# A change to a kernel

A Trainium2 kernel in raw Bass. Each change is traced through the code before it is run; then its result is given, and at the end why.

## The inputs

From the reference program:

~~~python
kernel_name = 'mk_cond_seq_d1_seqx_r4_0988b1'
~~~

The reference program's inputs, by name, type and shape:

~~~text
x: float32 [8, 512, 256]
itok_B_6_14: int32 [8]
L0_cond_ln_g: float32 [256]
L0_cond_ln_b: float32 [256]
L0_cond_subj_emb: float32 [32, 64]
L0_cond_hyp_w1: float32 [64, 128]
L0_cond_hyp_b1: float32 [128]
L0_cond_hyp_w2: float32 [128, 128]
L0_cond_hyp_b2: float32 [128]
L0_cond_sty_w1: float32 [128, 64]
L0_cond_sty_b1: float32 [64]
L0_cond_sty_w2: float32 [64, 512]
L0_cond_sty_b2: float32 [512]
L0_cond_router_w: float32 [256, 8]
L0_cond_exp_w1: float32 [8, 256, 1024]
L0_cond_exp_b1: float32 [8, 1024]
L0_cond_exp_w2: float32 [8, 1024, 256]
L0_cond_exp_b2: float32 [8, 256]
~~~

## The kernel

This version passes the check below. Parts that the changes do not touch are left out, as marked.

~~~python
from contextlib import ExitStack
import concourse.bass as bass
from concourse import mybir
F32 = mybir.dt.float32
F16 = mybir.dt.float16
I32 = mybir.dt.int32
ALU = mybir.AluOpType
ACT = mybir.ActivationFunctionType
AX_X = mybir.AxisListType.X
P = 128
B, T, D = 8, 512, 256
E, FF = 8, 1024
NSUBJ, SE, SH = 32, 64, 128
N = B * T
KD = D // P
FC = FF // P
JB = T // P
NJ = N // P
BP = 5
PARTS = ((0, BP * JB), (BP * JB, NJ))
NBLK = E * NJ
NH = NBLK // P
TILES = (2 * N + E * (P - 1)) // P
ROWS = N + P + 8
HROW = D + E
WSCALE = 64.0
LN_EPS, T_EPS = 1e-5, 1e-8
UNIT = 2 * FF
UNITS = 2 * E
CHUNK = 512
NSLOT = 8
NHG = 5
NQ = UNIT // CHUNK
FIRST = [(0, 0), (0, 2), (0, 1), (0, 3), (1, 0), (1, 1), (1, 2), (1, 3)]
CHUNKS = 2 * E * (UNIT // CHUNK)
V_LNG, V_LNB, V_HB1, V_HB2, V_SB1, V_SB2, VEC = 64, 66, 68, 69, 70, 71, 75
# ... lines 37 to 40 left out
P_RW = P_SW2 + 2 * D
P_SUBJ = P_RW + KD * E
P_END = P_SUBJ + SE
C_ID, C_SLOT, C_NEGT, C_SLOTCOL, C_Q, C_DJ, C_DESC, C_TOK2, C_T1024 = 0, 128, 256, 328, 400, 401, 405, 413, 415
C_KEY = C_T1024 + 72
C_LAST = C_KEY + E
C_EPS = C_LAST + NH * E
C_END = C_EPS + 2
def moe_kernel(nc, x, ids, exp_w1, exp_w2, exp_b2, params, consts, consts16, out):
    h_dram = nc.dram_tensor("h_rows", (ROWS, HROW), F32).ap()
# ... lines 51 to 56 left out
    with ExitStack() as ctx:
        def sb(name, shape, dt=F32):
            return ctx.enter_context(nc.sbuf_tensor(name, shape, dt))
        def sem(name):
            return ctx.enter_context(nc.semaphore(name))
# ... lines 62 to 66 left out
        BT = JB * D
        xs = [whi32[:, R0 + b * BT:R0 + (b + 1) * BT] for b in range(B)]
        hT = [whi32[:, R0 + (B + b) * BT:R0 + (B + b + 1) * BT] for b in range(6)]
        hrow = [wlo32[:, R0 + b * BT:R0 + (b + 1) * BT] for b in range(B)]
# ... lines 71 to 78 left out
        par_ = sb("par", [P, P_END])
# ... lines 80 to 97 left out
        g2 = sb("g2", [P, KD])
        bns = sb("bns", [P, B * JB, 6])
        mv = sb("mv", [P, B * JB, 2])
        lnv = sb("lnv", [P, 2, B * JB])
        tns = sb("tns", [P, B * KD, 6])
        tmv = sb("tmv", [P, B * KD, 2])
        tnv = sb("tnv", [P, 8, B * KD])
        hA = sb("hA", [P, B * KD])
        hB = sb("hB", [P, B * KD])
# ... lines 107 to 123 left out
        held_gp = sb("held_gp", [1, 2])
        held_ve = sb("held_ve", [1, 1])
        banks = [ctx.enter_context(nc.psum_tensor(f"bank{i}", [P, 512], F32)) for i in range(8)]
        bk_T = banks[0:6]
        bk_back = (banks[7], banks[5])
        bk_log = (banks[6], banks[4])
        bk_small = banks[4]
        bk_warm = (banks[6], banks[0])
        bk_cnt = banks[1]
        bk_pre = banks[2]
        bk_col = banks[3]
# ... lines 135 to 138 left out
        ident = cst[:, C_ID:C_ID + P]
# ... lines 140 to 159 left out
        s_nrm, s_xn, s_tr, s_mc, s_h2 = (sem("token_norm_ready"), sem("x_normalised"), sem("x_transposed"),
                                         sem("modulation_ready"), sem("h_modulated"))
        s_back, s_log, s_hrow, s_hst = sem("h_rows_transposed"), sem("logits_done"), sem("h_rows_copied"), sem("h_rows_stored")
        s_v, s_gp = sem("vector_chain"), sem("combine_chain")
# ... lines 164 to 187 left out
        def chunk_at(i):
            return FIRST[i] if i < len(FIRST) else (i // NQ, i % NQ)
        def chunks_of(t):
            if t < 3:
                return range(4 + 2 * t, 6 + 2 * t)
            return range(7 + t, min(8 + t, CHUNKS))
        def store_gates(engine, b):
            engine.dma_start(comb_v[b], comb[:, b * JB * E:(b + 1) * JB * E].rearrange("p (j e) -> p j e", e=E)).then_inc(s_combst, 16)
        block = ctx.enter_context(nc.Block())
        @block.sync
        def _(sp_):
            def load_x(b):
                sp_.dma_start(xs[b], x_v[b]).then_inc(s_x[b], 16)
            for b in range(2):
                load_x(b)
            sp_.dma_start(par_[:, :], params).then_inc(s_par, 16)
            for b in range(2, B):
                load_x(b)
            sp_.dma_start(c16[:, :], consts16).then_inc(s_cst16, 16)
            for b in range(B):
                sp_.dma_start(out_v[b], x_v[b]).then_inc(s_init, 16)
            sp_.dma_start(b2row[:, :], exp_b2.rearrange("e d -> (e d)").partition_broadcast(P)).then_inc(s_b2, 16)
            for b in range(B):
                sp_.wait_ge(s_hrow, 2 * b + 2)
                sp_.dma_start(h_v[b], hrow[b].rearrange("p (j d) -> p j d", j=JB)).then_inc(s_hst, 16)
            sp_.wait_ge(s_comb, 1)
            for b in range(BP):
                store_gates(sp_, b)
            sp_.wait_ge(s_ord, 1)
            order = expert_numbers(sp_, nei[0:1, 2, :])
            def load_chunk(i):
                u, q = chunk_at(i)
                e = order[u // 2]
                if u % 2 == 0:
                    src = w1_v[bass.ds(e, 1)][:, :, q // 2:q // 2 + 1, q % 2 * CHUNK:(q % 2 + 1) * CHUNK]
                else:
                    src = w2_v[bass.ds(e, 1)][:, :, 2 * q:2 * q + 2, :]
                src = src.rearrange("a p k f -> (a p) k f")
                sp_.dma_start(stage[:, i % NSLOT, :].rearrange("p (a n) -> p a n", a=src.shape[1]), src).then_inc(s_w[i % NSLOT], 16)
            for i in range(4):
                load_chunk(i)
            for i in range(4, 8):
                if i % 2 == 0:
                    sp_.wait_ge(s_gh[i // 2 - 2], 16)
                load_chunk(i)
            for i in range(8, CHUNKS):
                sp_.wait_ge(s_wlo, i - 3)
                load_chunk(i)
        @block.gpsimd
        def _(gp):
            gp.memset(zero[:, :], 0.0).then_inc(s_zero, 1)
            def normalise(b):
                gp.wait_ge(s_nrm, b // 2 + 1)
                for j in range(JB):
                    at = b * JB + j
                    ins = gp.tensor_scalar(xs[b][:, j * D:(j + 1) * D], xs[b][:, j * D:(j + 1) * D],
                                           mv[:, at, 0:1], lnv[:, 1, at:at + 1], ALU.subtract, ALU.mult)
                ins.then_inc(s_xn, 1)
            for b in range(B):
                normalise(b)
# ... lines 248 to 271 left out
            def gather(t):
                gp.wait_ge(s_tok, t + 1)
                if t >= NHG:
                    gp.wait_ge(s_gate, t - NHG + 1)
                carry(t, 0)
                gp.indirect_dma_start(out=hg[:, t % NHG, :], out_offset=None, in_=h_dram,
                                      in_offset=bass.IndirectOffsetOnAxis(ap=tok[:, t:t + 1], axis=0)).then_inc(s_gh[t % NHG], 16)
            def scatter(t):
# ... lines 280 to 283 left out
                gp.indirect_dma_start(out=out, out_offset=bass.IndirectOffsetOnAxis(ap=tok[:, t:t + 1], axis=0),
                                      in_=yout[:, t % 2, :], in_offset=None, compute_op=ALU.add).then_inc(s_sc, 16)
            gp.wait_ge(s_zero, 1)
            gp.wait_ge(s_hst, 16 * B)
            gp.wait_ge(s_spare, 16 * 4)
            gp.wait_ge(s_combst, 16 * B)
            for t in range(4):
                gather(t)
            gp.wait_ge(s_init, 16 * B)
            for t in range(TILES + 2):
                if t >= 2:
                    scatter(t - 2)
                if t + 4 < TILES:
                    gather(t + 4)
            gp.wait_ge(s_sc, 16 * TILES)
        @block.scalar
        def _(act):
# ... lines 301 to 309 left out
            S = nc.scalar.activation
            def deviation(i):
                act.wait_ge(s_lnv, i + 1)
                at = slice(2 * i * JB, (2 * i + 2) * JB)
                S(lnv[:, 0, at], mv[:, at, 1], ACT.Sqrt, bias=cst[:, C_EPS:C_EPS + 1]).then_inc(s_sd, 1)
            def time_deviation(i):
                act.wait_ge(s_tst, i + 1)
                for k in range(KD):
                    at = slice(2 * i * KD + k, (2 * i + 2) * KD, KD)
                    ins = S(tnv[:, 7, at], tmv[:, at, 1], ACT.Sqrt, bias=cst[:, C_EPS + 1:C_EPS + 2], scale=g2[:, k:k + 1])
                ins.then_inc(s_tsd, 1)
# ... lines 321 to 328 left out
            act.wait_ge(s_sty_pe, 4)
            S(sT[0:SH // 2, 3, :], bk_small[0:SH // 2, 3 * B:4 * B], ACT.Relu, bias=vcol[0:SH // 2, V_SB1:V_SB1 + 1]).then_inc(s_sty_a, 1)
            deviation(0)
            act.wait_ge(s_sty_pe, 5)
            for c in range(4):
                dst = (gam, bet)[c // 2][:, :].rearrange("p (b k) -> p k b", k=KD)[:, c % 2, :]
                S(dst, bk_small[:, (4 + c) * B:(5 + c) * B], ACT.Identity, bias=vcol[:, V_SB2 + c:V_SB2 + c + 1]).then_inc(s_sty_a, 1)
            deviation(1)
            act.wait_ge(s_sty_v, 1)
            S(sp[:, 1, :], sp[:, 0, :], ACT.Exp).then_inc(s_exp1, 1)
            act.wait_ge(s_u1, 1)
            S(sp[:, 3, :], sp[:, 2, :], ACT.Ln).then_inc(s_ln1, 1)
            deviation(2)
            def modulate(b):
                act.wait_ge(s_tr, b + 1)
                act.wait_ge(s_mc, b // 2 + 1)
                for k in range(KD):
                    at = b * KD + k
                    ins = S(hT[b][:, k * T:(k + 1) * T], bk_T[b % 3 * KD + k][:, :], ACT.Identity, bias=hB[:, at:at + 1], scale=hA[:, at:at + 1])
                ins.then_inc(s_h2, 1)
            def half_rows(b, g):
                act.wait_ge(s_back, 2 * b + g + 1)
                S(hrow[b][:, g * 512:(g + 1) * 512], bk_back[g if b >= 3 else 0][:, :], ACT.Copy).then_inc(s_hrow, 1)
            def router_exp(part, j0, j1):
                act.wait_ge(s_d, part + 1)
                S(ex[:, j0 * E:j1 * E], d1[:, j0 * E:j1 * E], ACT.Exp).then_inc(s_exp, 1)
            act.wait_ge(s_g2, 1)
            for b in range(0, B, 2):
                time_deviation(b // 2)
                modulate(b)
                modulate(b + 1)
                half_rows(b // 2, 0)
                if b == 0:
                    deviation(3)
                half_rows(b // 2, 1)
            router_exp(0, *PARTS[0])
            for b in range(4, 6):
                for g in range(2):
# ... lines 367 to 414 left out
        def _(pe):
            MM = nc.tensor.matmul
            zero16 = zero[:, :].bitcast(F16)
            def warm(n, bank=0):
                for _ in range(n):
                    MM(bk_warm[bank][:, 256:512], zero16[:, 0:P], zero16[:, 0:256], start=True, stop=True)
            def transposes(b):
                pe.wait_ge(s_xn, b + 1)
                if b >= 3:
                    pe.wait_ge(s_h2, b - 2)
                for k in range(KD):
                    for j in range(JB):
                        ins = nc.tensor.transpose(bk_T[b % 3 * KD + k][:, j * P:(j + 1) * P], xs[b][:, j * D + k * P:j * D + (k + 1) * P], ident)
                ins.then_inc(s_tr, 1)
            def logits(b):
                pe.wait_ge(s_h2, b + 1)
                for j in range(JB):
                    for k in range(KD):
                        at = (b * JB + j) * E
                        ins = MM(bk_log[b // BP][:, at:at + E], hT[b][:, k * T + j * P:k * T + (j + 1) * P], rw[:, k * E:(k + 1) * E],
                                 start=(k == 0), stop=(k == KD - 1))
                ins.then_inc(s_log, 1)
            def back(b, g):
                if b < 3:
                    if b + g > 0:
                        pe.wait_ge(s_hrow, 2 * b + g)
                elif b == 3:
                    if g == 0:
                        pe.wait_ge(s_hrow, 6)
                    else:
                        pe.wait_ge(s_h2, 6)
                else:
                    pe.wait_ge(s_hrow, 2 * b + g - 1)
                for j in range(2 * g, 2 * g + 2):
                    for k in range(KD):
                        at = (j % 2) * D + k * P
                        ins = nc.tensor.transpose(bk_back[g if b >= 3 else 0][:, at:at + P], hT[b][:, k * T + j * P:k * T + (j + 1) * P], ident)
                ins.then_inc(s_back, 1)
            pe.wait_ge(s_zero, 1)
            warm(24)
# ... lines 455 to 470 left out
            ins.then_inc(s_sty_pe, 1)
            warm(18)
            pe.wait_ge(s_cst, 16)
            transposes(0)
            warm(8)
            transposes(1)
            warm(8)
            pe.wait_ge(s_sty_a, 8)
            transposes(2)
            warm(44)
            transposes(3)
            back(0, 0)
            transposes(4)
            logits(0)
            back(0, 1)
            logits(1)
            transposes(5)
            back(1, 0)
            transposes(6)
            logits(2)
            back(1, 1)
            transposes(7)
            logits(3)
            back(2, 0)
            logits(4)
            back(2, 1)
            logits(5)
            back(3, 0)
            logits(6)
            logits(7)
            back(3, 1)
            for b in range(4, B):
                for g in range(2):
                    back(b, g)
            pe.wait_ge(s_cst16, 16)
            pe.wait_ge(s_sel, 2)
            MM(bk_cnt[:, 0:NBLK], ones16, selh[:, :], start=True, stop=True).then_inc(s_cnt, 1)
            pe.wait_ge(s_perm, 1)
            for h in range(NH):
                ins = MM(bk_col[:, h:h + 1], selp[:, 1 + h * P:1 + (h + 1) * P], ones16[:, 0:1], start=True, stop=True)
            ins.then_inc(s_ccol, 1)
# ... lines 512 to 522 left out
            def slot_table(t, par):
                pe.wait_ge(s_step, t + 1)
                if t > 0:
                    pe.wait_ge(s_tok, t)
                for h in range(NH):
                    ins = MM(bk_tab[:, 0:P + 2], step16[:, par, h, :], table[:, h, :], start=(h == 0), stop=(h == NH - 1))
                ins.then_inc(s_tab, 1)
            def tile_transpose(t):
                pe.wait_ge(s_gh[t % NHG], 16 * (t // NHG + 1))
                for k in range(KD):
                    ins = nc.tensor.transpose(bk_g[:, k * P:(k + 1) * P], hg[:, t % NHG, k * P:(k + 1) * P], ident)
                ins.then_inc(s_gt, 1)
            def products(half, t, e, ty, e_y):
                yhalf = 1 - half
                if t is not None:
                    par = t % 2
                    if half == 0:
                        pe.wait_ge(s_lo, t + 1)
                    if t == 0:
                        pe.wait_ge(s_wlo, 2 + 2 * half)
                    elif t % 8 == 0 and half == 0 and t < 8 * E:
                        pe.wait_ge(s_wlo, NQ * (t // 4 + 1))
                    if t > 0:
                        pe.wait_ge(s_relu, 2 * t + half - 1)
                if ty is not None:
                    par_y = ty % 2
                    pe.wait_ge(s_split, 2 * ty + yhalf + 1)
                    if ty == 0:
                        pe.wait_ge(s_wlo, NQ + 2 + 2 * yhalf)
                    elif ty % 8 == 0 and yhalf == 0 and ty < 8 * E:
                        pe.wait_ge(s_wlo, NQ * (ty // 4 + 2))
                for i in range(4):
                    lhs, rhs = {}, {}
                    if t is not None:
                        c = 4 * half + i
                        lhs = {(w, k): weights(w, e, k * FF + c * P, P) for w in range(2) for k in range(KD)}
                    if ty is not None:
                        c = 4 * yhalf + i
                        rhs = {w: weights(w, e_y, UNIT + c * D, D) for w in range(2)}
                    if not isinstance(e, int):
                        for a in lhs.values():
                            pe.lower_ap(a, for_matmul_weights=True)
                    if not isinstance(e_y, int):
                        for a in rhs.values():
                            pe.lower_ap(a)
                    if t is not None:
                        o = bk_hid[half][:, i * P:(i + 1) * P]
                        n = 0
                        for w, halves in ((0, (hThi, hTlo)), (1, (hThi,))):
                            for k in range(KD):
                                for h in halves:
                                    hid_ins = MM(o, lhs[w, k], h[:, par, k * P:(k + 1) * P], start=(n == 0), stop=(n == 3 * KD - 1))
                                    n += 1
                    if ty is not None:
                        c = 4 * yhalf + i
                        n = 3 * c
                        for h, ws in ((hidhi, (0, 1)), (hidlo, (0,))):
                            for w in ws:
                                y_ins = MM(bk_y[par_y][:, 0:D], h[:, par_y, c * P:(c + 1) * P], rhs[w], start=(n == 0), stop=(n == 3 * FC - 1))
                                n += 1
                if t is not None:
                    hid_ins.then_inc(s_hm, 1)
                if ty is not None:
                    y_ins.then_inc(s_ym, 1)
            slot_table(0, 0)
            slot_table(1, 1)
            slot_table(2, 0)
            slot_table(3, 1)
            warm(20, 1)
            tile_transpose(0)
            es = [0] * 10
            for t in range(TILES + 1):
                def tile(u):
                    return u if 0 <= u < TILES else None
# ... lines 597 to 601 left out
                products(0, tile(t), e0, tile(t - 2), e2)
                if t + 1 < TILES:
                    tile_transpose(t + 1)
                if t + 4 < TILES:
                    slot_table(t + 4, t % 2)
                products(1, tile(t), e0, tile(t - 1), e1)
            products(0, None, 0, TILES - 1, es[TILES % 8 + 1])
        @block.vector
        def _(ve):
            links = [0]
            def mark(ins):
                links[0] += 1
                ins.then_inc(s_v, 1)
                return links[0]
            def link(ins):
                ve.wait_ge(s_v, mark(ins))
            V = nc.vector
# ... lines 619 to 630 left out
            def stats(b, j0=0, j1=JB):
                if j0 == 0:
                    ve.wait_ge(s_x[b], 16)
                for j in range(j0, j1):
                    ins = V.bn_stats(bns[:, b * JB + j, :], xs[b][:, j * D:(j + 1) * D])
                return mark(ins)
            def moments(i, done):
                ve.wait_ge(s_v, done)
                ve.memset(held_ve[:, :], 0.0)
                for at in range(2 * i * JB, (2 * i + 2) * JB):
                    ins = V.bn_aggr(mv[:, at, :], bns[:, at, :])
                ins.then_inc(s_lnv, 1)
            def inverse(i):
                at = slice(2 * i * JB, (2 * i + 2) * JB)
                ve.wait_ge(s_sd, i + 1)
                V.reciprocal(lnv[:, 1, at], lnv[:, 0, at]).then_inc(s_nrm, 1)
            def time_stats(b, k):
                ve.wait_ge(s_tr, b + 1)
                return mark(V.bn_stats(tns[:, b * KD + k, :], bk_T[b % 3 * KD + k][:, :]))
            def time_moments(i, done):
                ve.wait_ge(s_v, done)
                ve.memset(held_ve[:, :], 0.0)
                for at in range(2 * i * KD, (2 * i + 2) * KD):
                    ins = V.bn_aggr(tmv[:, at, :], tns[:, at, :])
                ins.then_inc(s_tst, 1)
# ... lines 656 to 659 left out
            def mean_gained(i):
                ve.wait_ge(s_tst, i + 1)
                return mark(V.tensor_tensor(pairs(cols(1, i)), pairs(tmv[:, 2 * i * KD:(2 * i + 2) * KD, 0]), g_bk, ALU.mult))
            def mean_of_h(i, done):
                ve.wait_ge(s_v, done)
                return mark(V.tensor_tensor(pairs(cols(3, i)), pairs(cols(1, i)), b_bk, ALU.add))
            def less_mean(i, done):
                V.tensor_tensor(pairs(cols(2, i)), pairs(gam[:, 2 * i * KD:(2 * i + 2) * KD]), g_bk, ALU.mult)
                ve.wait_ge(s_v, done)
                return mark(V.tensor_tensor(pairs(cols(5, i)), b_bk, pairs(cols(3, i)), ALU.subtract))
            def less_mean_gam(i, done):
                ve.wait_ge(s_v, done)
                return mark(V.tensor_tensor(cols(6, i), cols(5, i), gam[:, 2 * i * KD:(2 * i + 2) * KD], ALU.mult))
            def time_inverse(i):
                ve.wait_ge(s_tsd, i + 1)
                return mark(V.reciprocal(cols(4, i), cols(7, i)))
            def scales(i, done):
                ve.wait_ge(s_v, done)
                V.tensor_tensor(hA[:, 2 * i * KD:(2 * i + 2) * KD], cols(4, i), cols(2, i), ALU.mult)
                return mark(V.tensor_tensor(cols(0, i), cols(4, i), cols(6, i), ALU.mult))
            def shifts(i, done):
                at = slice(2 * i * KD, (2 * i + 2) * KD)
                ve.wait_ge(s_v, done)
                V.tensor_tensor(hB[:, at], cols(0, i), bet[:, at], ALU.add).then_inc(s_mc, 1)
            def select(part, j0, j1):
                n = j1 - j0
                def over(i):
                    return m8[:, i, j0:j1].unsqueeze(2).broadcast_to([P, n, E])
                ve.wait_ge(s_log, j1 // JB)
                desc_b = desc.unsqueeze(1).broadcast_to([P, n, E])
                lg3 = bk_log[part][:, j0 * E:j1 * E].rearrange("p (j e) -> p j e", e=E)
                d1_, d2_, oh1_ = (a[:, j0 * E:j1 * E] for a in (d1, d2, oh1))
                d13, d23, oh13, tm3 = (a[:, j0 * E:j1 * E].rearrange("p (j e) -> p j e", e=E) for a in (d1, d2, oh1, tm))
                link(V.tensor_reduce(m8[:, 0, j0:j1], lg3, AX_X, ALU.max))
                V.tensor_tensor(d13, lg3, over(0), ALU.subtract).then_inc(s_d, 1)
                ve.wait_ge(s_d, part + 1)
                link(V.scalar_tensor_tensor(out=tm3, in0=d13, scalar=0.0, in1=desc_b, op0=ALU.is_ge, op1=ALU.mult))
# ... lines 697 to 707 left out
            def reciprocal(part, j0, j1):
                ve.wait_ge(s_sum, part + 1)
                V.reciprocal(m8[:, 5, j0:j1], m8[:, 4, j0:j1]).then_inc(s_rec, 1)
            ve.wait_ge(s_par, 16)
            V.tensor_tensor(g2[:, :], g_k, g_k, ALU.mult).then_inc(s_g2, 1)
            stats(0)
            moments(0, stats(1))
            stats(2)
            inverse(0)
            moments(1, stats(3))
            ve.wait_ge(s_sty_a, 8)
            V.scalar_tensor_tensor(out=sp[:, 0, :], in0=gam[:, :], scalar=-1.0, in1=gam[:, :], op0=ALU.mult, op1=ALU.min).then_inc(s_sty_v, 1)
            stats(4)
            inverse(1)
            stats(5, 0, 2)
            ve.wait_ge(s_exp1, 1)
            V.tensor_scalar(sp[:, 2, :], sp[:, 1, :], 1.0, None, ALU.add).then_inc(s_u1, 1)
            stats(5, 2, 3)
            ve.wait_ge(s_u1, 1)
            n = mark(V.tensor_scalar(sp[:, 4, :], sp[:, 2, :], -1.0, None, ALU.add))
            last = stats(5, 3, 4)
            ve.wait_ge(s_v, n)
            V.tensor_scalar(sp[:, 5, :], sp[:, 4, :], 0.0, None, ALU.is_equal)
            n = mark(V.tensor_scalar(sp[:, 0, :], sp[:, 4, :], 1e-30, None, ALU.max))
            moments(2, last)
            ve.wait_ge(s_v, n)
            n = mark(V.reciprocal(sp[:, 4, :], sp[:, 0, :]))
            time_stats(0, 0)
            ve.wait_ge(s_v, n)
            ve.wait_ge(s_ln1, 1)
            n = mark(V.tensor_tensor(sp[:, 0, :], sp[:, 3, :], sp[:, 4, :], ALU.mult))
            time_stats(0, 1)
            ve.wait_ge(s_v, n)
            n = mark(V.tensor_tensor(sp[:, 4, :], sp[:, 0, :], sp[:, 5, :], ALU.add))
            inverse(2)
            time_stats(1, 0)
            ve.wait_ge(s_v, n)
            n = mark(V.tensor_tensor(sp[:, 0, :], sp[:, 4, :], sp[:, 1, :], ALU.mult))
            last = time_stats(1, 1)
            ve.wait_ge(s_v, n)
            n = mark(V.scalar_tensor_tensor(out=sp[:, 4, :], in0=gam[:, :], scalar=0.0, in1=sp[:, 0, :], op0=ALU.max, op1=ALU.add))
            time_moments(0, last)
            ve.wait_ge(s_v, n)
            gam_done = mark(V.tensor_scalar(gam[:, :], sp[:, 4, :], T_EPS, None, ALU.add))
            n = mean_gained(0)
            stats(6, 0, 1)
            n = mean_of_h(0, n)
            stats(6, 1, 2)
            ve.wait_ge(s_v, gam_done)
            n = less_mean(0, n)
            stats(6, 2, 3)
            less_mean_gam(0, n)
            n = time_inverse(0)
            stats(6, 3, 4)
            shifts(0, scales(0, n))
            moments(3, stats(7))
            time_stats(2, 0)
            time_stats(2, 1)
            inverse(3)
            time_stats(3, 0)
            time_moments(1, time_stats(3, 1))
            n = mean_gained(1)
            time_stats(4, 0)
            n = mean_of_h(1, n)
            n = less_mean(1, n)
            time_stats(4, 1)
            less_mean_gam(1, n)
            n = time_inverse(1)
            shifts(1, scales(1, n))
            time_stats(5, 0)
            time_moments(2, time_stats(5, 1))
            less_mean_gam(2, less_mean(2, mean_of_h(2, mean_gained(2))))
            shifts(2, scales(2, time_inverse(2)))
            for k in range(KD):
                time_stats(6, k)
            time_stats(7, 0)
            time_moments(3, time_stats(7, 1))
            less_mean_gam(3, less_mean(3, mean_of_h(3, mean_gained(3))))
            shifts(3, scales(3, time_inverse(3)))
            select(0, *PARTS[0])
# ... lines 788 to 816 left out
            def slot_steps(t, par):
                for h in range(NH):
                    ins = V.tensor_scalar(step16[:, par, h, :], slotrow, stcol[:, h:h + 1], cst[:, C_NEGT + t:C_NEGT + t + 1],
                                          ALU.subtract, ALU.is_ge)
                ins.then_inc(s_step, 1)
# ... lines 822 to 826 left out
            def tokens_compare(t):
                ve.wait_ge(s_tab, t + 1)
                V.tensor_scalar(junk[:, :], bk_tab[:, 0:P], cst[:, C_SLOTCOL + t:C_SLOTCOL + t + 1], None, ALU.is_le).then_inc(s_dv, 1)
                V.tensor_tensor_reduce(rj[:, :], bk_tab[:, P:P + 2], cst[:, C_TOK2:C_TOK2 + 2], 1.0, 0.0,
                                       ALU.mult, ALU.add, rt[:, t % 2, 1:2]).then_inc(s_dv, 1)
            def tokens_count(par, done):
                ve.wait_ge(s_dv, done)
                V.tensor_reduce(rt[:, par, 0:1], junk[:, :], AX_X, ALU.add).then_inc(s_dv, 1)
            def tokens_place(par, done):
                ve.wait_ge(s_dv, done)
                V.tensor_scalar(rt[:, par, 2:3], rt[:, par, 0:1], float(P), qcol, ALU.is_ge, ALU.mult)
                V.scalar_tensor_tensor(out=rt[:, par, 3:4], in0=rt[:, par, 0:1], scalar=float(JB), in1=rt[:, par, 1:2],
                                       op0=ALU.mult, op1=ALU.add).then_inc(s_dv, 1)
            def tokens_index(t, par, done):
                ve.wait_ge(s_dv, done)
                V.tensor_tensor(tok[:, t:t + 1], rt[:, par, 2:3], rt[:, par, 3:4], ALU.add).then_inc(s_tok, 1)
            def gate(t, e):
                V.tensor_copy(gates[:, t:t + 1], hg[:, t % NHG, bass.ds(e + D, 1)]).then_inc(s_gate, 1)
            def w_lo(i):
                u, q = chunk_at(i)
                at = slice(u * UNIT + q * CHUNK, u * UNIT + (q + 1) * CHUNK)
                ve.wait_ge(s_whi, i + 1)
                V.scalar_tensor_tensor(out=wlo[:, at], in0=stage[:, i % NSLOT, :], scalar=WSCALE, in1=whi[:, at],
                                       op0=ALU.mult, op1=ALU.subtract).then_inc(s_wlo, 1)
            def tile_lo(t, par):
                ve.wait_ge(s_hi, t + 1)
                V.tensor_tensor(hTlo[:, par, :], bk_g[:, 0:D], hThi[:, par, :], ALU.subtract).then_inc(s_lo, 1)
            def split_hi(t, par, half):
                ve.wait_ge(s_relu, 2 * t + half + 1)
                a, b = half * 512, half * 512 + 512
                V.tensor_copy(hidhi[:, par, a:b], hid32[:, par, a:b]).then_inc(s_dv, 1)
            def split_lo(par, half, done):
                a, b = half * 512, half * 512 + 512
                ve.wait_ge(s_dv, done)
                V.tensor_tensor(hidlo[:, par, a:b], hid32[:, par, a:b], hidhi[:, par, a:b], ALU.subtract).then_inc(s_split, 1)
# ... lines 862 to 866 left out
            def rank_starts():
                link(V.tensor_copy(ne[:, 4, :], nei[:, 5, :]))
                link(V.tensor_tensor_scan(ne[:, 8, :], zero[:, 0:E], ne[:, 4, :], 0.0, ALU.add, ALU.add))
                V.tensor_copy(ne[:, 10, :], nei[:, 2, :])
                link(V.tensor_tensor(ne[:, 9, :], ne[:, 8, :], ne[:, 4, :], ALU.subtract))
                V.tensor_copy(ne[:, 11, 0:1], ne[:, 10, 0:1])
                link(V.tensor_tensor(ne[:, 11, 1:E], ne[:, 10, 1:E], ne[:, 10, 0:E - 1], ALU.subtract))
            def ranks_begun():
                t1024 = cst[:, C_T1024:C_T1024 + 72].unsqueeze(2).broadcast_to([P, 72, E])
                V.tensor_tensor(ge3, t1024, ne[:, 9, :].unsqueeze(1).broadcast_to([P, 72, E]), ALU.is_ge).then_inc(s_rk, 1)
# ... lines 877 to 883 left out
            def expert_of_tiles():
                ve.wait_ge(s_rk, 3)
                V.tensor_reduce(rkf[:, :], ge3, AX_X, ALU.add).then_inc(s_rk, 1)
            def tile_experts():
                ve.wait_ge(s_rk, 4)
                V.tensor_copy(etile[:, 2:74], rkf[:, :]).then_inc(s_et, 1)
            at = 0
            for t in range(4):
                tokens_compare(t)
                tokens_count(t % 2, at + 2)
                tokens_place(t % 2, at + 3)
                tokens_index(t, t % 2, at + 4)
                at += 4
                if t < 3:
                    slot_steps(t + 2, t % 2)
                if t < 2:
                    w_lo(2 * t)
                    w_lo(2 * t + 1)
            slot_steps(5, 1)
            tile_lo(0, 0)
            rank_starts()
            ve.wait_ge(s_b2, 16)
            es = [order[0]] * 6
            for t in range(TILES):
                if t >= 8 and t % 4 == 0:
                    if t == 8:
                        ve.wait_ge(s_et, 1)
                    es = expert_numbers(ve, etile[0:1, t:t + 6])
                par, other, tokens = t % 2, 1 - t % 2, t + 4 < TILES
                gate(t, es[2 + t % 4])
                if t >= 2:
                    bias_y(t - 2, par, es[t % 4])
                split_hi(t, par, 0)
                if tokens:
                    tokens_compare(t + 4)
                if t + 1 < TILES:
                    tile_lo(t + 1, other)
                if t >= 1 and t + 5 < TILES:
                    slot_steps(t + 5, other)
                split_lo(par, 0, at + 1)
                n = 1
                if tokens:
                    tokens_count(par, at + 3)
                    n = 4
                split_hi(t, par, 1)
                if tokens:
                    tokens_place(par, at + 4)
                split_lo(par, 1, at + n + 1)
                if tokens:
                    tokens_index(t + 4, par, at + 6)
                at += 6 if tokens else 2
                for i in chunks_of(t):
                    w_lo(i)
                if t == 3:
                    ranks_begun()
                if t == 4:
# ... lines 940 to 968 left out
        at = k * NJ + NJ - 1
# ... lines 970 to 986 left out
    for at, n in ((V_LNG, "ln_g"), (V_LNB, "ln_b"), (V_HB1, "hyp_b1"), (V_HB2, "hyp_b2"), (V_SB1, "sty_b1"), (V_SB2, "sty_b2"),
                  ):
        put(at, down(a[n]))
    for at, n in ((P_HW1, "hyp_w1"), (P_HW2, "hyp_w2"), (P_SW1, "sty_w1"), (P_SW2, "sty_w2"), (P_SUBJ, "subj_emb")):
# ... lines 991 to 994 left out
def kernel(**inputs):
# ... lines 996 to 1003 left out
    for name in ("x", "itok_B_6_14", "exp_w1", "exp_w2", "exp_b2", "params", "consts", "consts16"):
        arrays[f"in_{name}"] = a[name]
        args.append(nc.dram_tensor(f"in_{name}", a[name].shape, mybir.dt.from_np(a[name].dtype), kind="ExternalInput").ap())
    args.append(nc.dram_tensor("out_rows", (ROWS, D), F32, kind="ExternalOutput").ap())
# ... lines 1008 to 1011 left out
~~~

## The check

Each version is built for the chip and then run in the instruction-level simulator with its race detector on. The run must end, and the outputs must be finite and agree with the reference within bounds. A version can fail by a data race, a semaphore race, a deadlock, NaN or inf, wrong values, a read of memory that it has not written, or a refusal by the build. The simulator fills memory that was never written with NaN and refuses most reads of bytes that still belong to an earlier tile.

## Change 1, to the kernel above

~~~diff
--- before.py
+++ after.py
@@ -30,6 +30,7 @@
 CHUNK = 512
 NSLOT = 8
 NHG = 5
+LEAD4 = 10
 NQ = UNIT // CHUNK
 FIRST = [(0, 0), (0, 2), (0, 1), (0, 3), (1, 0), (1, 1), (1, 2), (1, 3)]
 CHUNKS = 2 * E * (UNIT // CHUNK)
@@ -98,7 +99,7 @@
         g2 = sb("g2", [P, KD])
         bns = sb("bns", [P, B * JB, 6])
         mv = sb("mv", [P, B * JB, 2])
-        lnv = sb("lnv", [P, 2, B * JB])
+        lnv = sb("lnv", [P, 3, B * JB])
         tns = sb("tns", [P, B * KD, 6])
         tmv = sb("tmv", [P, B * KD, 2])
         tnv = sb("tnv", [P, 8, B * KD])
@@ -124,11 +125,11 @@
         held_gp = sb("held_gp", [1, 2])
         held_ve = sb("held_ve", [1, 1])
         banks = [ctx.enter_context(nc.psum_tensor(f"bank{i}", [P, 512], F32)) for i in range(8)]
-        bk_T = banks[0:6]
+        bk_T = banks[0:5]
         bk_back = (banks[7], banks[5])
-        bk_log = (banks[6], banks[4])
+        bk_log = (banks[6], banks[1])
         bk_small = banks[4]
-        bk_warm = (banks[6], banks[0])
+        bk_warm = (banks[6], banks[0], banks[1])
         bk_cnt = banks[1]
         bk_pre = banks[2]
         bk_col = banks[3]
@@ -191,6 +192,10 @@
             if t < 3:
                 return range(4 + 2 * t, 6 + 2 * t)
             return range(7 + t, min(8 + t, CHUNKS))
+        def ahead(t):
+            if t < LEAD4:
+                return range(t + 3, t + 4)
+            return range(t + 3 if t == LEAD4 else t + 4, min(t + 5, TILES))
         def store_gates(engine, b):
             engine.dma_start(comb_v[b], comb[:, b * JB * E:(b + 1) * JB * E].rearrange("p (j e) -> p j e", e=E)).then_inc(s_combst, 16)
         block = ctx.enter_context(nc.Block())
@@ -241,7 +246,7 @@
                 for j in range(JB):
                     at = b * JB + j
                     ins = gp.tensor_scalar(xs[b][:, j * D:(j + 1) * D], xs[b][:, j * D:(j + 1) * D],
-                                           mv[:, at, 0:1], lnv[:, 1, at:at + 1], ALU.subtract, ALU.mult)
+                                           lnv[:, 1, at:at + 1], lnv[:, 2, at:at + 1], ALU.mult, ALU.add)
                 ins.then_inc(s_xn, 1)
             for b in range(B):
                 normalise(b)
@@ -287,14 +292,14 @@
             gp.wait_ge(s_hst, 16 * B)
             gp.wait_ge(s_spare, 16 * 4)
             gp.wait_ge(s_combst, 16 * B)
-            for t in range(4):
+            for t in range(3):
                 gather(t)
             gp.wait_ge(s_init, 16 * B)
             for t in range(TILES + 2):
                 if t >= 2:
                     scatter(t - 2)
-                if t + 4 < TILES:
-                    gather(t + 4)
+                for u in ahead(t):
+                    gather(u)
             gp.wait_ge(s_sc, 16 * TILES)
         @block.scalar
         def _(act):
@@ -333,34 +338,46 @@
             for c in range(4):
                 dst = (gam, bet)[c // 2][:, :].rearrange("p (b k) -> p k b", k=KD)[:, c % 2, :]
                 S(dst, bk_small[:, (4 + c) * B:(5 + c) * B], ACT.Identity, bias=vcol[:, V_SB2 + c:V_SB2 + c + 1]).then_inc(s_sty_a, 1)
-            deviation(1)
             act.wait_ge(s_sty_v, 1)
             S(sp[:, 1, :], sp[:, 0, :], ACT.Exp).then_inc(s_exp1, 1)
             act.wait_ge(s_u1, 1)
             S(sp[:, 3, :], sp[:, 2, :], ACT.Ln).then_inc(s_ln1, 1)
-            deviation(2)
+            deviation(1)
             def modulate(b):
-                act.wait_ge(s_tr, b + 1)
+                act.wait_ge(s_tr, 2 * b + 2)
                 act.wait_ge(s_mc, b // 2 + 1)
                 for k in range(KD):
                     at = b * KD + k
-                    ins = S(hT[b][:, k * T:(k + 1) * T], bk_T[b % 3 * KD + k][:, :], ACT.Identity, bias=hB[:, at:at + 1], scale=hA[:, at:at + 1])
-                ins.then_inc(s_h2, 1)
+                    S(hT[b][:, k * T:(k + 1) * T], bk_T[at % 5][:, :], ACT.Identity, bias=hB[:, at:at + 1], scale=hA[:, at:at + 1]).then_inc(s_h2, 1)
             def half_rows(b, g):
                 act.wait_ge(s_back, 2 * b + g + 1)
-                S(hrow[b][:, g * 512:(g + 1) * 512], bk_back[g if b >= 3 else 0][:, :], ACT.Copy).then_inc(s_hrow, 1)
+                S(hrow[b][:, g * 512:(g + 1) * 512], bk_back[g][:, :], ACT.Copy).then_inc(s_hrow, 1)
             def router_exp(part, j0, j1):
                 act.wait_ge(s_d, part + 1)
                 S(ex[:, j0 * E:j1 * E], d1[:, j0 * E:j1 * E], ACT.Exp).then_inc(s_exp, 1)
             act.wait_ge(s_g2, 1)
-            for b in range(0, B, 2):
-                time_deviation(b // 2)
-                modulate(b)
-                modulate(b + 1)
-                half_rows(b // 2, 0)
-                if b == 0:
-                    deviation(3)
-                half_rows(b // 2, 1)
+            time_deviation(0)
+            modulate(0)
+            deviation(2)
+            modulate(1)
+            time_deviation(1)
+            half_rows(0, 0)
+            modulate(2)
+            modulate(3)
+            deviation(3)
+            half_rows(0, 1)
+            half_rows(1, 0)
+            time_deviation(2)
+            half_rows(1, 1)
+            modulate(4)
+            modulate(5)
+            half_rows(2, 0)
+            time_deviation(3)
+            half_rows(2, 1)
+            modulate(6)
+            modulate(7)
+            half_rows(3, 0)
+            half_rows(3, 1)
             router_exp(0, *PARTS[0])
             for b in range(4, 6):
                 for g in range(2):
@@ -418,37 +435,31 @@
             def warm(n, bank=0):
                 for _ in range(n):
                     MM(bk_warm[bank][:, 256:512], zero16[:, 0:P], zero16[:, 0:256], start=True, stop=True)
-            def transposes(b):
-                pe.wait_ge(s_xn, b + 1)
-                if b >= 3:
-                    pe.wait_ge(s_h2, b - 2)
-                for k in range(KD):
-                    for j in range(JB):
-                        ins = nc.tensor.transpose(bk_T[b % 3 * KD + k][:, j * P:(j + 1) * P], xs[b][:, j * D + k * P:j * D + (k + 1) * P], ident)
+            def transposes(b, k):
+                if k == 0:
+                    pe.wait_ge(s_xn, b + 1)
+                at = b * KD + k
+                if at >= 5:
+                    pe.wait_ge(s_h2, at - 4)
+                for j in range(JB):
+                    ins = nc.tensor.transpose(bk_T[at % 5][:, j * P:(j + 1) * P], xs[b][:, j * D + k * P:j * D + (k + 1) * P], ident)
                 ins.then_inc(s_tr, 1)
-            def logits(b):
-                pe.wait_ge(s_h2, b + 1)
-                for j in range(JB):
+            def logits(b, half):
+                if half == 0:
+                    pe.wait_ge(s_h2, 2 * b + 2)
+                for j in range(2 * half, 2 * half + 2):
                     for k in range(KD):
                         at = (b * JB + j) * E
                         ins = MM(bk_log[b // BP][:, at:at + E], hT[b][:, k * T + j * P:k * T + (j + 1) * P], rw[:, k * E:(k + 1) * E],
                                  start=(k == 0), stop=(k == KD - 1))
                 ins.then_inc(s_log, 1)
             def back(b, g):
-                if b < 3:
-                    if b + g > 0:
-                        pe.wait_ge(s_hrow, 2 * b + g)
-                elif b == 3:
-                    if g == 0:
-                        pe.wait_ge(s_hrow, 6)
-                    else:
-                        pe.wait_ge(s_h2, 6)
-                else:
+                if b > 0:
                     pe.wait_ge(s_hrow, 2 * b + g - 1)
                 for j in range(2 * g, 2 * g + 2):
                     for k in range(KD):
                         at = (j % 2) * D + k * P
-                        ins = nc.tensor.transpose(bk_back[g if b >= 3 else 0][:, at:at + P], hT[b][:, k * T + j * P:k * T + (j + 1) * P], ident)
+                        ins = nc.tensor.transpose(bk_back[g][:, at:at + P], hT[b][:, k * T + j * P:k * T + (j + 1) * P], ident)
                 ins.then_inc(s_back, 1)
             pe.wait_ge(s_zero, 1)
             warm(24)
@@ -471,40 +482,63 @@
             ins.then_inc(s_sty_pe, 1)
             warm(18)
             pe.wait_ge(s_cst, 16)
-            transposes(0)
+            transposes(0, 0)
+            transposes(0, 1)
             warm(8)
-            transposes(1)
-            warm(8)
+            transposes(1, 0)
+            transposes(1, 1)
+            warm(10)
             pe.wait_ge(s_sty_a, 8)
-            transposes(2)
-            warm(44)
-            transposes(3)
+            transposes(2, 0)
+            warm(6)
+            transposes(2, 1)
+            transposes(3, 0)
+            transposes(3, 1)
+            logits(0, 0)
+            transposes(4, 0)
+            logits(0, 1)
             back(0, 0)
-            transposes(4)
-            logits(0)
+            logits(1, 0)
             back(0, 1)
-            logits(1)
-            transposes(5)
+            logits(1, 1)
+            transposes(4, 1)
+            transposes(5, 0)
             back(1, 0)
-            transposes(6)
-            logits(2)
+            transposes(5, 1)
+            logits(2, 0)
             back(1, 1)
-            transposes(7)
-            logits(3)
+            logits(2, 1)
+            transposes(6, 0)
+            logits(3, 0)
+            transposes(6, 1)
             back(2, 0)
-            logits(4)
+            logits(3, 1)
+            transposes(7, 0)
+            transposes(7, 1)
+            logits(4, 0)
             back(2, 1)
-            logits(5)
+            logits(4, 1)
             back(3, 0)
-            logits(6)
-            logits(7)
+            logits(5, 0)
+            warm(3, 2)
             back(3, 1)
-            for b in range(4, B):
+            logits(5, 1)
+            warm(5, 2)
+            logits(6, 0)
+            warm(5, 2)
+            logits(6, 1)
+            warm(5, 2)
+            logits(7, 0)
+            back(4, 0)
+            logits(7, 1)
+            back(4, 1)
+            for b in range(5, B):
                 for g in range(2):
                     back(b, g)
             pe.wait_ge(s_cst16, 16)
             pe.wait_ge(s_sel, 2)
             MM(bk_cnt[:, 0:NBLK], ones16, selh[:, :], start=True, stop=True).then_inc(s_cnt, 1)
+            warm(20, 1)
             pe.wait_ge(s_perm, 1)
             for h in range(NH):
                 ins = MM(bk_col[:, h:h + 1], selp[:, 1 + h * P:1 + (h + 1) * P], ones16[:, 0:1], start=True, stop=True)
@@ -584,11 +618,13 @@
                     hid_ins.then_inc(s_hm, 1)
                 if ty is not None:
                     y_ins.then_inc(s_ym, 1)
+            warm(5, 1)
             slot_table(0, 0)
+            warm(6, 1)
             slot_table(1, 1)
+            warm(6, 1)
             slot_table(2, 0)
-            slot_table(3, 1)
-            warm(20, 1)
+            warm(6, 1)
             tile_transpose(0)
             es = [0] * 10
             for t in range(TILES + 1):
@@ -602,9 +638,11 @@
                 products(0, tile(t), e0, tile(t - 2), e2)
                 if t + 1 < TILES:
                     tile_transpose(t + 1)
-                if t + 4 < TILES:
-                    slot_table(t + 4, t % 2)
+                for u in ahead(t)[0:1]:
+                    slot_table(u, u % 2)
                 products(1, tile(t), e0, tile(t - 1), e1)
+                for u in ahead(t)[1:2]:
+                    slot_table(u, u % 2)
             products(0, None, 0, TILES - 1, es[TILES % 8 + 1])
         @block.vector
         def _(ve):
@@ -643,10 +681,15 @@
             def inverse(i):
                 at = slice(2 * i * JB, (2 * i + 2) * JB)
                 ve.wait_ge(s_sd, i + 1)
-                V.reciprocal(lnv[:, 1, at], lnv[:, 0, at]).then_inc(s_nrm, 1)
+                return mark(V.reciprocal(lnv[:, 1, at], lnv[:, 0, at]))
+            def shift(i, done):
+                at = slice(2 * i * JB, (2 * i + 2) * JB)
+                ve.wait_ge(s_v, done)
+                V.scalar_tensor_tensor(out=lnv[:, 2, at], in0=mv[:, at, 0], scalar=-1.0, in1=lnv[:, 1, at],
+                                       op0=ALU.mult, op1=ALU.mult).then_inc(s_nrm, 1)
             def time_stats(b, k):
-                ve.wait_ge(s_tr, b + 1)
-                return mark(V.bn_stats(tns[:, b * KD + k, :], bk_T[b % 3 * KD + k][:, :]))
+                ve.wait_ge(s_tr, b * KD + k + 1)
+                return mark(V.bn_stats(tns[:, b * KD + k, :], bk_T[(b * KD + k) % 5][:, :]))
             def time_moments(i, done):
                 ve.wait_ge(s_v, done)
                 ve.memset(held_ve[:, :], 0.0)
@@ -685,7 +728,7 @@
                 n = j1 - j0
                 def over(i):
                     return m8[:, i, j0:j1].unsqueeze(2).broadcast_to([P, n, E])
-                ve.wait_ge(s_log, j1 // JB)
+                ve.wait_ge(s_log, j1 // JB * 2)
                 desc_b = desc.unsqueeze(1).broadcast_to([P, n, E])
                 lg3 = bk_log[part][:, j0 * E:j1 * E].rearrange("p (j e) -> p j e", e=E)
                 d1_, d2_, oh1_ = (a[:, j0 * E:j1 * E] for a in (d1, d2, oh1))
@@ -713,36 +756,38 @@
             stats(0)
             moments(0, stats(1))
             stats(2)
-            inverse(0)
-            moments(1, stats(3))
+            n = inverse(0)
+            stats(3, 0, 1)
+            shift(0, n)
+            last = stats(3, 1, 4)
             ve.wait_ge(s_sty_a, 8)
             V.scalar_tensor_tensor(out=sp[:, 0, :], in0=gam[:, :], scalar=-1.0, in1=gam[:, :], op0=ALU.mult, op1=ALU.min).then_inc(s_sty_v, 1)
-            stats(4)
-            inverse(1)
-            stats(5, 0, 2)
+            moments(1, last)
+            stats(4, 0, 2)
             ve.wait_ge(s_exp1, 1)
             V.tensor_scalar(sp[:, 2, :], sp[:, 1, :], 1.0, None, ALU.add).then_inc(s_u1, 1)
-            stats(5, 2, 3)
+            stats(4, 2, 3)
             ve.wait_ge(s_u1, 1)
             n = mark(V.tensor_scalar(sp[:, 4, :], sp[:, 2, :], -1.0, None, ALU.add))
-            last = stats(5, 3, 4)
+            stats(4, 3, 4)
             ve.wait_ge(s_v, n)
             V.tensor_scalar(sp[:, 5, :], sp[:, 4, :], 0.0, None, ALU.is_equal)
             n = mark(V.tensor_scalar(sp[:, 0, :], sp[:, 4, :], 1e-30, None, ALU.max))
-            moments(2, last)
+            time_stats(0, 0)
             ve.wait_ge(s_v, n)
             n = mark(V.reciprocal(sp[:, 4, :], sp[:, 0, :]))
-            time_stats(0, 0)
+            time_stats(0, 1)
             ve.wait_ge(s_v, n)
             ve.wait_ge(s_ln1, 1)
             n = mark(V.tensor_tensor(sp[:, 0, :], sp[:, 3, :], sp[:, 4, :], ALU.mult))
-            time_stats(0, 1)
+            stats(5, 0, 1)
             ve.wait_ge(s_v, n)
             n = mark(V.tensor_tensor(sp[:, 4, :], sp[:, 0, :], sp[:, 5, :], ALU.add))
-            inverse(2)
+            nr = inverse(1)
             time_stats(1, 0)
             ve.wait_ge(s_v, n)
             n = mark(V.tensor_tensor(sp[:, 0, :], sp[:, 4, :], sp[:, 1, :], ALU.mult))
+            shift(1, nr)
             last = time_stats(1, 1)
             ve.wait_ge(s_v, n)
             n = mark(V.scalar_tensor_tensor(out=sp[:, 4, :], in0=gam[:, :], scalar=0.0, in1=sp[:, 0, :], op0=ALU.max, op1=ALU.add))
@@ -750,38 +795,45 @@
             ve.wait_ge(s_v, n)
             gam_done = mark(V.tensor_scalar(gam[:, :], sp[:, 4, :], T_EPS, None, ALU.add))
             n = mean_gained(0)
-            stats(6, 0, 1)
+            stats(5, 1, 2)
             n = mean_of_h(0, n)
-            stats(6, 1, 2)
             ve.wait_ge(s_v, gam_done)
             n = less_mean(0, n)
-            stats(6, 2, 3)
+            stats(5, 2, 3)
             less_mean_gam(0, n)
             n = time_inverse(0)
-            stats(6, 3, 4)
+            last = stats(5, 3, 4)
             shifts(0, scales(0, n))
-            moments(3, stats(7))
+            moments(2, last)
             time_stats(2, 0)
+            n = inverse(2)
             time_stats(2, 1)
-            inverse(3)
+            shift(2, n)
             time_stats(3, 0)
             time_moments(1, time_stats(3, 1))
             n = mean_gained(1)
-            time_stats(4, 0)
+            stats(6, 0, 1)
             n = mean_of_h(1, n)
             n = less_mean(1, n)
-            time_stats(4, 1)
+            stats(6, 1, 2)
             less_mean_gam(1, n)
             n = time_inverse(1)
+            stats(6, 2, 3)
             shifts(1, scales(1, n))
+            stats(6, 3, 4)
+            time_stats(4, 0)
+            moments(3, stats(7))
+            time_stats(4, 1)
+            n = inverse(3)
             time_stats(5, 0)
+            shift(3, n)
             time_moments(2, time_stats(5, 1))
             less_mean_gam(2, less_mean(2, mean_of_h(2, mean_gained(2))))
             shifts(2, scales(2, time_inverse(2)))
-            for k in range(KD):
-                time_stats(6, k)
-            time_stats(7, 0)
-            time_moments(3, time_stats(7, 1))
+            for b in (6, 7):
+                for k in range(KD):
+                    last = time_stats(b, k)
+            time_moments(3, last)
             less_mean_gam(3, less_mean(3, mean_of_h(3, mean_gained(3))))
             shifts(3, scales(3, time_inverse(3)))
             select(0, *PARTS[0])
@@ -887,21 +939,23 @@
             def tile_experts():
                 ve.wait_ge(s_rk, 4)
                 V.tensor_copy(etile[:, 2:74], rkf[:, :]).then_inc(s_et, 1)
-            at = 0
-            for t in range(4):
+            def lookup(t, at):
                 tokens_compare(t)
                 tokens_count(t % 2, at + 2)
                 tokens_place(t % 2, at + 3)
                 tokens_index(t, t % 2, at + 4)
-                at += 4
-                if t < 3:
-                    slot_steps(t + 2, t % 2)
-                if t < 2:
-                    w_lo(2 * t)
-                    w_lo(2 * t + 1)
-            slot_steps(5, 1)
+                return at + 4
+            at = lookup(0, 0)
+            slot_steps(2, 0)
+            at = lookup(1, at)
+            slot_steps(3, 1)
+            w_lo(0)
+            w_lo(1)
+            at = lookup(2, at)
             tile_lo(0, 0)
-            rank_starts()
+            w_lo(2)
+            w_lo(3)
+            slot_steps(4, 0)
             ve.wait_ge(s_b2, 16)
             es = [order[0]] * 6
             for t in range(TILES):
@@ -909,31 +963,41 @@
                     if t == 8:
                         ve.wait_ge(s_et, 1)
                     es = expert_numbers(ve, etile[0:1, t:t + 6])
-                par, other, tokens = t % 2, 1 - t % 2, t + 4 < TILES
+                par, other, to = t % 2, 1 - t % 2, ahead(t)
+                tokens = len(to) > 0
                 gate(t, es[2 + t % 4])
                 if t >= 2:
                     bias_y(t - 2, par, es[t % 4])
                 split_hi(t, par, 0)
                 if tokens:
-                    tokens_compare(t + 4)
+                    tokens_compare(to[0])
                 if t + 1 < TILES:
                     tile_lo(t + 1, other)
-                if t >= 1 and t + 5 < TILES:
-                    slot_steps(t + 5, other)
+                if t >= 1 and tokens and to[0] + 1 < TILES:
+                    slot_steps(to[0] + 1, (to[0] + 1) % 2)
                 split_lo(par, 0, at + 1)
                 n = 1
                 if tokens:
-                    tokens_count(par, at + 3)
+                    tokens_count(to[0] % 2, at + 3)
                     n = 4
+                if t < 2:
+                    for i in chunks_of(t):
+                        w_lo(i)
                 split_hi(t, par, 1)
                 if tokens:
-                    tokens_place(par, at + 4)
+                    tokens_place(to[0] % 2, at + 4)
                 split_lo(par, 1, at + n + 1)
                 if tokens:
-                    tokens_index(t + 4, par, at + 6)
+                    tokens_index(to[0], to[0] % 2, at + 6)
                 at += 6 if tokens else 2
-                for i in chunks_of(t):
-                    w_lo(i)
+                if t >= 2:
+                    for i in chunks_of(t):
+                        w_lo(i)
+                for u in to[1:2]:
+                    at = lookup(u, at)
+                    slot_steps(u + 1, (u + 1) % 2)
+                if t == 0:
+                    rank_starts()
                 if t == 3:
                     ranks_begun()
                 if t == 4:
~~~

### Trace

1. The diff, hunk by hunk.
 - New constant LEAD4 = 10; `lnv` grows from 2 to 3 rows (128 bytes a partition).
 - Banks: `bk_T` is banks 0-4, `bk_log` is (6, 1), `bk_warm` gains bank 1.
 - `ahead(t)` names the tiles looked up in trip t.
 - Pool `normalise` uses multiply and add from `lnv` rows 1 and 2. Pool gathers 3 tiles first, then `ahead(t)`.
 - ACT: `modulate` signals s_h2 per k and reads `at % 5`; `half_rows` uses `bk_back[g]`; new order.
 - PE: `transposes(b, k)`, `logits(b, half)`, `back` waits, warm calls, new order, tables by `ahead`.
 - Vector: `inverse` marks s_v, `shift` raises s_nrm, `time_stats` per bank, `select` waits for doubled s_log, stats reordered, `lookup` prologue, moved `w_lo` and `rank_starts`.

2. LayerNorm values. `shift` writes `lnv[:, 2] = mean * -1 * lnv[:, 1]`, and Pool computes `x * lnv1 + lnv2` = (x - mean) * rstd. Row 2 is written before s_nrm rises, and `shift` waits for the mark of `inverse`. Pool reads after `s_nrm >= b//2 + 1`. Both [P,1] scalars are fp32 in SBUF. In-place x is safe because shift(i) follows moments(i), whose stats have read x. Stats coverage: 3 as 0-1 and 1-4; 4 as 0-2, 2-3, 3-4; 5 and 6 in four single pieces; 7 whole. Each moments call waits for the last mark of its pair.

3. Rotation of `bk_T`. Transpose number at writes bank at % 5 and waits `s_h2 >= at - 4`. The bank's former user at - 5 is released by the s_h2 increment numbered at - 4. at = 5 waits 1, at = 11 waits 7, at = 15 waits 11. Vector's read of the former tile is covered too: `modulate` waits s_mc, raised after that pair's time_moments. at = 4 takes bank 4, which is `bk_small`; `pe.wait_ge(s_sty_a, 8)` comes before `transposes(2, 0)`. ACT and Vector never read one of these banks together, for the same s_mc reason. PE issues at = 0..15 in order, so `s_tr >= at + 1` names the right transpose.

4. Does bank 1 as `bk_log[1]` collide with `bk_T[1]`? Users of bank 1 are at = 1, 6, 11. logits(5, 0) waits `s_h2 >= 12`, which is modulate(5), k = 1, the read of at = 11. No at = 16 exists. Logits of b = 5..7 fill columns 160..255, and warm writes 256..511. Warm's start clears bits over the whole bank, as the Trainium skill's PSUM page says, but every logit group is finished in two consecutive matmuls, so none is open across a warm. Vector reads the logits in bank 1 only after s_log 16, the last logits(7, 1), with no later bank-1 warm. Then `bk_cnt` overwrites columns 0..255 after `s_sel >= 2`. The printed select reads lg3 only in the max and the d13 subtraction, and the second is awaited through s_d before selection continues. The final s_sel increment is unseen, but it has to follow the selection that `selh` holds.

5. `bk_back`. back number m = 2b + g uses bank m % 2 of the pair and waits `s_hrow >= m - 1`, the copy of m - 2. m = 2 waits 1, m = 7 waits 6, m = 8 waits 7. Backs 0 and 1 open banks 7 and 5, and bank 5 is no longer in `bk_T`. Each back follows a logits call of at least the same b, so hT is ready. PE order of backs is 0..15, matching s_back.

6. Is there a cycle in the front phase?
 - Start: ACT reaches Exp and Ln, then deviation(1); Vector has issued moments(1) before and asks for s_sd 2 after s_ln1. s_tr 1..4 need only s_nrm 1, raised by shift(0).
 - at = 5 needs modulate(0), which needs shifts(0). ACT's deviation(2) needs moments(2), printed right after shifts(0) with no wait on a later transpose. inverse(2) then opens. at = 7 needs modulate(1), after deviation(2).
 - time_deviation(1) needs s_tr 8, present. half_rows(0, 0) needs back(0, 0), after at = 8 (s_h2 4, s_xn 5 from shift(2)).
 - deviation(3) needs moments(3), placed before time_stats(4, 1). at = 9 needs s_h2 5.
 - back(1, 0) waits s_hrow 1, before half_rows(0, 1) is needed. at = 11 needs s_h2 7, at = 13 needs 9 from modulate(4) after half_rows(1, 1), whose back(1, 1) precedes at = 12.
 - half_rows(2, 0) follows back(2, 0). time_deviation(3) needs s_tr 16, which needs s_h2 11 from modulate(5). half_rows(2, 1) needs back(2, 1) with s_hrow 4. back(4, 0) waits 7 from half_rows(3, 0).
 The chain advances everywhere.

7. The softplus chain in `sp`. sp4 is rewritten by the reciprocal after sp5 and sp0, marked in n and awaited. sp0 is rewritten after s_exp1. nr and n are separate names, so `shift(1, nr)` waits for its own mark. gam_done is awaited before less_mean(0). Nothing lost.

8. Tile coverage. TILES = 9208 // 128 = 71. Prologue 0..2; t = 0..9 gives 3..12; t = 10 gives 13, 14; t = 11 gives 15; t = 66 gives 70; t = 67 on is empty, including PE's t = 71. Pool, PE and Vector share the function.

9. Steps and table parity. Prologue writes steps 2, 3, 4 (0 and 1 lie in lines left out). t = 0 writes none, t = 1 writes 5, t = 9 writes 13, t = 10 writes 14 in the body and 15 after lookup(14), t = 11 writes 16. PE's slot_table(u) waits s_step u + 1 and s_tok u. Overwriting parity u % 2 needs table u - 2 done: steps(4) follows lookup(2), s_tab 3; steps(5) follows compare(4), s_tab 5; steps(15) follows compare(14), s_tab 15. Could t = 10 stall? PE issues table 14 after products(1, 10); it needs steps 14 and tok 13, both in Vector's body, tok 13 after only that product. It opens.

10. s_dv arithmetic. In the body split_hi is at + 1, compare + 3, count + 4, second split_hi + 5, place + 6; the waits 1, 3, 4, 5, 6 match. lookup adds four after `at += 6`. rt's parity is to[0] % 2, as compare writes it.

11. hg slots. gather(u) waits `s_gate >= u - 4`, i.e. gate(u - 5). That gate follows tile_lo(u - 5) on Vector, behind s_hi and the tile transpose by the printed chain (tile_hi is left out). Gather 14 needs gate 9. Pool's scatter(t - 2) before gather(t + 3) still leaves transpose t + 1 fed from trip t - 2. carry and scatter are left out.

12. Moved `w_lo`. Order stays 0, 1, 2, 3, then 4, 5 at t = 0 and 6, 7 at t = 1. tile_lo(0) before w_lo(2) needs gather 0 and the PE transpose, which needs table 2 and tok 2, all earlier. products(1, 0) wants s_wlo 4, products for y 0 want 6 and 8, supplied in time. Loads 4 and 6 wait gathers 0 and 1. ACT's w_hi placement is left out; the split_hi(t, 1) now behind w_lo is not something a printed ACT or PE step needs first. rank_starts at t = 0 precedes ranks_begun at t = 3.

13. Warm in bank 0 after the count: the last reader of bank 0 is modulate(7), behind logits(7, 0)'s s_h2 16. The other printed matmuls in between write banks 1, 2, 3, or `bk_tab`, whose bank is left out. The former warm(20, 1) ran just after a slot table with no wait for its reader, which points to another bank.

14. Weighing. No printed step yields a fault. Residual risk is hidden waits in old s_tr or s_h2 units, and w_hi's position. The riskiest new access is the logits write into bank 1 over transpose 11; `pe.wait_ge(s_h2, 2 * b + 2)` closes it. The forecast is a pass.

Verdict before the run: it passes the check (chance of passing: 84 in 100).

### Result

The version passed the check. It also gave the right result on a Trainium2 chip.

## Why change 1 passed

A near version failed with a data race:

~~~text
PsumBankConflict: PSUM bank conflict (core 0): DVE READ(bank6) and the earlier PE WRITE(bank6) both use PSUM bank 6, partitions 0-31, and nothing orders them: the earlier instruction is PE instruction #221 and engine DVE is only synchronized with PE instructions through #214.
Prior Instruction I-6341 :  PE Matmult out=[dt.float32@bank6_set+256:[[512, 128], [1, 256]]] in=[dt.float16@zero_set:[[528, 128], [1, 256]], dt.float16@zero_set:[[528, 128], [1, 128]]] start_tensor_calc=True stop_tensor_calc=True tile_size=(128, 128) tile_position=(0, 0) 
[cut]
~~~

From that version to this one:

~~~diff
--- before.py
+++ after.py
@@ -130,5 +130,5 @@
         bk_log = (banks[6], banks[1])
         bk_small = banks[4]
-        bk_warm = (banks[6], banks[0])
+        bk_warm = (banks[6], banks[0], banks[1])
         bk_cnt = banks[1]
         bk_pre = banks[2]
@@ -520,13 +520,13 @@
             logits(4, 1)
             back(3, 0)
-            warm(3)
             logits(5, 0)
+            warm(3, 2)
             back(3, 1)
             logits(5, 1)
-            warm(5)
+            warm(5, 2)
             logits(6, 0)
-            warm(5, 1)
+            warm(5, 2)
             logits(6, 1)
-            warm(5, 1)
+            warm(5, 2)
             logits(7, 0)
             back(4, 0)
~~~

The easiest break is a bank shared between PE's filler matmuls and a reader. `select(0, ...)` waits `s_log` for 10 increments, the last from `logits(4, 1)`, and then reads bank 6. `back(3, 0)` follows, and the near version then ran `warm(3)` into bank 6, columns 256 to 511, which nothing orders against that read. The message fits: a float16 matmul at `bank6_set+256`, PE #221, with DVE ordered only through #214. If #214 is the last matmul of `logits(4, 1)`, the 4 transposes and 3 warms end on #221; the message names no source line, so this is likely.

The passing version puts these warms in bank 1 and starts them after `logits(5, 0)`. Its `pe.wait_ge(s_h2, 2 * b + 2)` is 12, after ACT has read transpose 11 from bank 1. `select` reads bank 1 only at `s_log` 16, and no bank-1 warm follows `logits(7, 1)`. The `warm(5, 1)` calls before `logits(7, 0)` would also have written bank 0, where transpose 15 may still be unread; not run as a first failure.

The deciding rule is the Trainium skill's PSUM page: two engines must be ordered by bank and quadrant, even at disjoint columns. The message applies it.

The trace in hindsight. The forecast was right. Step 4 decided it for bank 1: `s_h2 >= 12` before the first logits there, and no bank-1 warm after `s_log` 16. It did not ask who writes bank 6 after `s_log` 10, when `select(0, ...)` starts reading. The printed order answers that: no warm or logits call writes bank 6 from there until selection. Steps 4, 9, 11 and 12 leaned on left-out lines (selection's end, steps 0 and 1, `tile_hi`, `carry`, `scatter`, `w_hi`), and step 13 guessed the bank of `bk_tab`. The pass settles those doubts for the simulator, and the chip run gave the right result.

To carry over. When filler matmuls are added or banks reassigned, list for each filler every reader of its whole bank that is already released at that point, disjoint columns included, and find the wait that orders them.
